# A change to a kernel

A Trainium2 kernel in raw Bass. Each change is traced through the code before it is run; then its result is given, and at the end why.

## The inputs

From the reference program:

~~~python
kernel_name = 'mk_gnn_ffn_d2_gnn_r8_3aae04'
~~~

The reference program's inputs, by name, type and shape:

~~~text
x: float32 [2500, 256]
src: int32 [40000]
dst: int32 [40000]
edge_type_8: int32 [40000]
L0_gnn_W1: float32 [8, 256, 256]
L0_gnn_self_w1: float32 [256, 256]
L0_gnn_b1: float32 [256]
L0_gnn_W2: float32 [8, 256, 256]
L0_gnn_self_w2: float32 [256, 256]
L0_gnn_b2: float32 [256]
L0_ffn_Wg: float32 [8, 256]
L0_ffn_bg: float32 [8]
L0_ffn_W1: float32 [8, 1024, 256]
L0_ffn_b1: float32 [8, 1024]
L0_ffn_W2: float32 [8, 256, 1024]
L0_ffn_b2: float32 [8, 256]
L1_gnn_W1: float32 [256, 256]
L1_gnn_b1: float32 [256]
L1_gnn_W2: float32 [256, 256]
L1_gnn_b2: float32 [256]
L1_gnn_W3: float32 [256, 128]
L1_gnn_b3: float32 [128]
L1_gnn_Wp: float32 [128, 256]
L1_gnn_bp: float32 [256]
L1_ffn_Wr: float32 [256, 8]
L1_ffn_br: float32 [8]
L1_ffn_ln_g: float32 [8, 256]
L1_ffn_ln_b: float32 [8, 256]
L1_ffn_W1: float32 [8, 256, 1024]
L1_ffn_b1: float32 [8, 1024]
L1_ffn_W2: float32 [8, 1024, 256]
L1_ffn_b2: float32 [8, 256]
~~~

## The kernel

This version passes the check below. Parts that the changes do not touch are left out, as marked.

~~~python
from collections import namedtuple
from contextlib import ExitStack, contextmanager
import concourse.bass as bass
from concourse import mybir
F32 = mybir.dt.float32
U32 = mybir.dt.uint32
F16 = mybir.dt.float16
F32R = mybir.dt.float32r
I32 = mybir.dt.int32
ALU = mybir.AluOpType
ACT = mybir.ActivationFunctionType
AX = mybir.AxisListType
P = 128
NODES = 2500
D = 256
KD = D // P
# ... lines 17 to 20 left out
ETILES = -(-EDGES // P)
EFULL = EDGES // P
EREST = EDGES - EFULL * P
ECH = -(-ETILES // P)
ELASTCH = ETILES - (ECH - 1) * P
REL = 8
GROUP = 4
GROUPS = (ETILES + TILES - 1 + TILES * (GROUP - 1)) // GROUP
PLACES = GROUPS * GROUP
# ... lines 30 to 38 left out
NARROWS = NPAD // NARROW
PER = P // NARROW
WINDOW = 6
# ... lines 42 to 48 left out
NODEW = (0, KD * D, 2 * KD * D, 2 * KD * D + KD * D // 2, 2 * KD * D + KD * D // 2 + D)
ACCW = D + 1
E = 8
H = 1024
HC = H // P
HB = H // 512
TOPK = 2
MTILES = (NPAD * TOPK + E * (P - 1)) // P
SLOTS = MTILES * P
W1E = KD * H
UNITW = KD * H
W2E = HC * D
# ... lines 61 to 68 stand in the diff
NEG = -3.0e38
RELW = KD * (REL + 1) * D
# ... lines 71 to 77 stand in the diff
    return not (isinstance(i, int) and i == 0)
class Chain:
    def __init__(self, eng, sem, base=0):
        self.eng, self.sem, self.base, self.n = eng, sem, base, 0
    def __call__(self, ins):
        ins.then_inc(self.sem, 1)
        self.n += 1
        self.eng.wait_ge(self.sem, self.base + self.n)
class Count:
    def __init__(self, sem):
        self.sem, self.base = sem, 0
# ... lines 89 to 91 left out
class Program:
    def __init__(self, nc, a, out, ctx):
        self.nc, self.a, self.out = nc, a, out
        def sb(name, shape, dt=F32):
            return ctx.enter_context(nc.sbuf_tensor(name, shape, dt))
# ... lines 97 to 104 left out
        self.gidx = [sb("gidx_relation", [P, ETILES], U32), sb("gidx_node", [P, ETILES], U32)]
# ... lines 106 to 129 left out
        self.experts_loaded = ctx.enter_context(nc.semaphore("experts_loaded"))
        self.experts_late = ctx.enter_context(nc.semaphore("experts_late"))
        self.gathered = [Count(ctx.enter_context(nc.semaphore(f"gathered{s}"))) for s in range(RINGROWS)]
        self.regathered = [Count(ctx.enter_context(nc.semaphore(f"regathered{s}"))) for s in range(BACKROWS)]
        self.added = [Count(ctx.enter_context(nc.semaphore(f"added_to_rows{s}"))) for s in range(2)]
# ... lines 135 to 137 left out
        self.pace = lambda: None
        def dram(name, shape):
            return nc.dram_tensor(name, shape, F32, kind="Internal").ap()
        self.tab_rel = dram("tab_rel", [NPAD * REL, D])
        self.tab_node = dram("tab_node", [NPAD, D])
        self.tab_half = dram("tab_half", [NPAD, D // 2])
        self.xsum = dram("x_sum", [ROWS, D])
        self.tab_counts = nc.dram_tensor("tab_counts", [TILES, P, NPAD], F16, kind="Internal").ap()
        self.split_weights = dram("split_weights", [(UNITS + LATE) // 2, P, 2 * WE])
# ... lines 147 to 156 left out
    def scoped(self, ctx, name, cols):
        self.scopes += 1
        return ctx.enter_context(self.nc.sbuf_tensor(f"{name}_{self.scopes}", [P, cols], F32))
    @contextmanager
    def relational_memory(self):
        with ExitStack() as ctx:
            halves = self.scoped(ctx, "relation_halves", 2 * RELW + 4 * D)
# ... lines 164 to 184 left out
    def count_memory(self):
        with ExitStack() as ctx:
# ... lines 187 to 193 left out
            turned = f32r("turned", 4 * D)
# ... lines 195 to 214 left out
    def run(self):
        a = self.a
        with self.relational_memory(), self.working():
            self.constants()
            self.edge_layout(self.relational(a["L0_gnn_W1"], a["L0_gnn_self_w1"]))
            self.transform(self.prep_norm, self.relation_groups(), self.tab_rel, halves=True, split=0)
            self.aggregate(self.tab_rel, self.gidx[0], D,
                           self.both(self.relational(a["L0_gnn_W2"], a["L0_gnn_self_w2"], bias=a["L0_gnn_b1"]),
                                     self.gate_weights(a["L0_ffn_WgT"], a["L0_gnn_b2"], self.wsmall[:, 0:D])),
                           0, count=True)
            self.transform(self.prep_sum, self.relation_groups(), self.tab_rel, relu=True, halves=True, split=1, degrees=True,
# ... lines 226 to 232 stand in the diff
            self.statistics(second=True)
            self.transform(self.prep_norm, self.node_groups(0), self.tab_node, halves=True, keep=True)
            for layer in range(3):
                self.node_layer(layer)
        with self.ring_memory():
            with self.working():
# ... lines 239 to 247 stand in the diff
        with self.stage_block() as (block, sem):
            masked = sem("masked")
            @block.gpsimd
            def _(pool):
                nc.gpsimd.memset(self.x[:, (TILES - 1) * D:TILES * D], 0.0)
                nc.gpsimd.memset(self.acc[:, :].rearrange("p (t w) -> p t w", w=ACCW)[:, :, D:ACCW], 0.0)
                nc.gpsimd.iota(self.iota_e[:, :], [[0, TILES], [1, E]], base=-E, channel_multiplier=0,
# ... lines 255 to 265 left out
    def fetch_x(self, sp, loaded):
        x = self.a["x"]
        xv = self.x[:, 0:(TILES - 1) * D].rearrange("p (t d) -> p t d", d=D)
        sp.dma_start(xv, x[0:(TILES - 1) * P, :].rearrange("(t p) d -> p t d", p=P)).then_inc(loaded, 16)
        sp.dma_start(self.x[0:LAST, (TILES - 1) * D:TILES * D], x[(TILES - 1) * P:NODES, :]).then_inc(loaded, 16)
        return 2
    def store_x(self, to):
        def store(sp, stored):
            sp.dma_start(to[0:NPAD, :].rearrange("(t p) d -> p t d", p=P), self.x[:, :].rearrange("p (t d) -> p t d", d=D)).then_inc(stored, 16)
            sp.dma_start(to[NPAD:ROWS, :], self.x[:, 0:D]).then_inc(stored, 16)
            return 2
        return store
    def both(self, *fetches):
        return lambda sp, loaded: sum(f(sp, loaded) for f in fetches)
    def edge_layout(self, fetch):
        nc, a = self.nc, self.a
        W = ECH * P
        with ExitStack() as ctx:
            names = ("dst", "src", "edge_type_8")
            big = self.rest
            at = [big[:, k * W:(k + 1) * W].bitcast(I32) for k in range(5)]
            raw, whole, part = at[0:3], at[3], at[4]
            col = lambda k, n=W: big[:, k:k + n]
            dstf, srcf, bucketf, narrowf, g0, key, low = (col((5 + k) * W) for k in range(7))
# ... lines 290 to 292 left out
            narrows = [col(12 * W + (ECH + 6) * PLACES + 2 * ECH * TILES + k * NARROWS, NARROWS) for k in range(2 * ECH)]
# ... lines 294 to 296 left out
            first, n, groups, base4, end4, valid4, shift, weight, of_bucket = (sc[0:TILES, 6 * ECH + k:6 * ECH + k + 1] for k in range(9))
# ... lines 298 to 305 left out
            (fetched, variance, rooted, x_loaded, padded, loaded, link, numbered, compared, bounded, counted, based, spread_ready, spread,
             keys_ready, turned, chosen, placed, ranked, done) = sem(
# ... lines 308 to 318 left out
            def _(sp):
                sp.wait_ge(padded, 3)
                for r, name in zip(raw, names):
                    full = a[name][0:EFULL * P].rearrange("(t e) -> t e", e=P)
                    for c in range(ECH):
                        k = min(P, EFULL - c * P)
                        sp.dma_start(r[0:k, c * P:(c + 1) * P], full[c * P:c * P + k, :]).then_inc(loaded, 16)
                    k = EFULL - (ECH - 1) * P
                    sp.dma_start(r[k:k + 1, (ECH - 1) * P:(ECH - 1) * P + EREST],
                                 a[name][EFULL * P:EDGES].rearrange("(t e) -> t e", t=1)).then_inc(loaded, 16)
                self.fetch_x(sp, x_loaded)
                sp.wait_ge(fetched, 16 * fetch(sp, fetched))
            @block.vector
            def _(dve):
                step = Chain(dve, link)
                v = nc.vector
                dve.wait_ge(loaded, 16 * 3 * (ECH + 1))
# ... lines 336 to 366 left out
                v.tensor_copy(groups, groups_int).then_inc(counted, 1)
# ... lines 368 to 459 left out
    def small(self, to, of, rows=KD, bias=None, bias_to=None):
        def fetch(sp, loaded):
            sp.dma_start(to.rearrange("p (k o) -> p k o", k=rows), of.rearrange("(k p) o -> p k o", p=P)).then_inc(loaded, 16)
            if bias is not None:
                row = self.bias[:, 0:bias.shape[0]] if bias_to is None else bias_to
                sp.dma_start(row, self.spread(bias)).then_inc(loaded, 16)
            return 1 + (bias is not None)
        return fetch
    def relational(self, of, self_of, bias=None):
        to, own = self.raw[:, 0:KD * REL * D], self.raw[:, KD * REL * D:RELW]
        to, of = to.rearrange("p (k r o) -> p k r o", k=KD, r=REL), of.rearrange("r (k p) o -> p k r o", p=P)
        def fetch(sp, loaded):
            for k in range(KD):
                self.pace()
                sp.dma_start(to[:, k], of[:, k]).then_inc(loaded, 16)
            self.pace()
            return KD + self.small(own, self_of, bias=bias)(sp, loaded)
# ... lines 477 to 481 left out
    def statistics(self, residual=False, second=False, fetch=None):
        nc = self.nc
        x3 = self.x[:, :].rearrange("p (t d) -> p t d", d=D)
        with self.stage_block() as (block, sem):
            link, variance, rooted, first_in, fetched, node_high = sem("link", "variance", "rooted", "first_in", "fetched", "node_high")
# ... lines 487 to 489 left out
            def _(sp):
# ... lines 491 to 504 left out
                sp.wait_ge(fetched, 16 * (n + 1))
# ... lines 506 to 531 left out
            def _(act):
                if second:
                    act.wait_ge(first_in, 16)
                    nc.scalar.activation(self.node_split[0][:, 0:NODEW[1]], self.node_raw[:, 0:NODEW[1]], ACT.Copy).then_inc(node_high, 1)
                self.root(act, variance, rooted)
                if second:
                    act.wait_ge(fetched, 16 * 9)
                    nc.scalar.activation(self.node_split[0][:, NODEW[1]:], self.node_raw[:, NODEW[1]:], ACT.Copy).then_inc(node_high, 1)
# ... lines 540 to 557 left out
    def prep_norm(self, i, s):
# ... lines 559 to 561 left out
    def prep_scaled(self, layer):
        bias, width = self.node_bias(layer), self.node_width(layer)
        def prep(i, s):
# ... lines 565 to 579 left out
    def strip_of(self, eng, layer, b):
        n = layer * TILES + b
        eng.wait_ge(self.strip_in[n % STRIPS], 16 * (n // STRIPS + 1))
# ... lines 583 to 586 left out
    def relation_groups(self):
# ... lines 588 to 595 left out
        groups = [([weights((KD * REL + k) * D, D) for k in range(KD)], D, self_term)]
# ... lines 597 to 608 left out
    def gate_groups(self):
        def put(ps, i, s):
            return self.nc.scalar.activation(self.scratch[:, bass.ds(i * E, E)], ps, ACT.Copy)
        return [([self.wgate[:, k * E:(k + 1) * E] for k in range(KD)], E, put)]
    def transform(self, *what, **how):
        with self.stage_block() as (block, sem):
            program = self.transformation(sem, *what, **how)
            @block.vector
            def _(dve):
                program.vector(dve)
            @block.gpsimd
            def _(pool):
                program.gpsimd(pool)
            @block.tensor
            def _(pe):
                program.tensor(pe)
            @block.scalar
            def _(act):
                program.scalar(act)
# ... lines 628 to 645 stand in the diff
            unit_high, unit_low, part_high, part_low, link, degree, rooted = sem(
                "unit_high", "unit_low", "part_high", "part_low", "link", "degree", "rooted")
            raw, half = ([self.units[k][:, u * UNITW:(u + 1) * UNITW] for u in range(2)] for k in range(2))
        def part(of, g):
            if g == 0:
                return of[:, KD * REL * D:RELW]
            return of[:, 0:KD * REL * D].rearrange("p (k c) -> p k c", k=KD)[:, :, (g - 1) * 512:g * 512]
        def bank(g, i, n):
            return self.ps[2 + (g if ng > 1 else i % 2)][:, 0:n]
        def vector(dve):
            v = nc.vector
            def ready(i):
                if kept and i >= 2:
                    dve.wait_ge(rows_kept, i - 1)
                prep(i, i % 2).then_inc(rows_ready, 1)
            def take(i):
                dve.wait_ge(turned, i + 1)
                if i >= 2:
                    dve.wait_ge(bank_full[ng - 1], i - 1)
                p = psT[i % 2][:, 0:chunks * P]
                if halves:
                    high, low = (r[:, 0:chunks * P] for r in self.row_halves[i % 2])
                    if relu:
                        v.tensor_single_scalar(high, p, 0.0, ALU.max).then_inc(high_ready, 1)
                    else:
                        v.tensor_copy(high, p).then_inc(high_ready, 1)
                    dve.wait_ge(high_ready, i + 1)
                    if relu:
                        v.scalar_tensor_tensor(out=low, in0=p, scalar=0.0, in1=high, op0=ALU.max, op1=ALU.subtract).then_inc(hT_ready, 1)
                    else:
                        v.tensor_tensor(low, p, high, ALU.subtract).then_inc(hT_ready, 1)
                elif relu:
# ... lines 678 to 687 stand in the diff
                                ALU.subtract).then_inc(part_low, 1)
            ready(0)
            if staged:
                low_part(0)
            for i in range(TILES):
                if i + 1 < TILES:
                    ready(i + 1)
                take(i)
# ... lines 696 to 703 stand in the diff
                    v.tensor_tensor(raw[u % 2].bitcast(F32R), raw[u % 2], half[u % 2].bitcast(F32R), ALU.subtract).then_inc(unit_low, 1)
            if degrees:
                counts = self.acc[:, :].rearrange("p (t w) -> p t w", w=ACCW)[:, :, D:ACCW]
                self.inverse_root(dve, Chain(dve, link), self.dinv, counts, 1.0, degree, rooted)
        def gpsimd(pool):
            if x_bias is not None:
                for i in range(TILES):
                    pool.wait_ge(bank_full[0], i + 1)
                    nc.gpsimd.tensor_tensor(self.x_tile(i), self.x_tile(i), x_bias, ALU.add)
            if not keep:
                return
            for i in range(TILES):
                high, low = (self.node_tile(0, i)[:, k * width:(k + 1) * width] for k in range(2))
                pool.wait_ge(bank_free[0], i + 1)
                nc.gpsimd.tensor_tensor(low, self.acc_tile(i, width), high, ALU.subtract)
        def tensor(pe):
            def turn(i):
                pe.wait_ge(rows_ready, i + 1)
                for k in range(chunks):
                    last = nc.tensor.transpose(psT[i % 2][:, k * P:(k + 1) * P], self.hn[i % 2][:, k * P:(k + 1) * P], self.ident[:, :])
                last.then_inc(turned, 1)
            def multiply(i):
                pe.wait_ge(hT_ready, i + 1)
# ... lines 727 to 742 left out
        def scalar(act):
            def load_unit(u):
                act.dma_start(raw[u % 2], self.a["ffn_units"][split * per_split + u]).then_inc(unit_in[u % 2], 16)
            def store_unit(u):
                s, w = u % 2, split * per_split + u
                act.wait_ge(unit_low, u + 1)
                to = self.split_weights[w // 2].rearrange("p (h w c) -> p h w c", h=2, w=2)[:, :, w % 2, :]
                act.dma_start(to[:, 0, :], half[s]).then_inc(unit_stored[s], 16)
                act.dma_start(to[:, 1, :], raw[s]).then_inc(unit_stored[s], 16)
            def unit_step(i):
                u = i // 2
                if i % 2 == 1:
                    if 0 <= u - 1 < per_split:
                        store_unit(u - 1)
                    if u < per_split:
                        act.wait_ge(unit_in[u % 2], 16 * (u // 2 + 1))
                        nc.scalar.activation(half[u % 2].bitcast(F32R), raw[u % 2], ACT.Copy).then_inc(unit_high, 1)
                elif 2 <= u < per_split:
                    act.wait_ge(unit_stored[u % 2], 32 * (u // 2))
                    load_unit(u)
            if staged:
                for u in range(2):
# ... lines 765 to 772 stand in the diff
                    nc.scalar.activation(self.acc_tile(i), self.hn[i % 2][:, :], ACT.Copy).then_inc(rows_kept, 1)
                for g, (_, n, put) in enumerate(groups):
                    if staged and g == 1 and i >= 2:
                        act.wait_ge(stored[i % 2], i // 2 * 16)
                    act.wait_ge(bank_full[g], i + 1)
                    last = put(bank(g, i, n), i, i % 2)
# ... lines 779 to 786 stand in the diff
                for s in range(2):
                    act.wait_ge(unit_stored[s], 32 * (per_split // 2))
            if degrees:
                self.root(act, degree, rooted)
        def sync(sp):
            fetches = fetch(sp, fetched) if fetch is not None else 0
            if keep:
# ... lines 794 to 797 left out
            if fetches:
                sp.wait_ge(fetched, 16 * fetches)
            if table is None:
                return
            if kept:
                for s in range(2):
                    sp.wait_ge(rows_kept, TILES // 2 * (s + 1))
# ... lines 805 to 810 left out
            for i in range(TILES):
# ... lines 812 to 816 left out
                else:
                    sp.dma_start(table[i * P:(i + 1) * P, :], self.acc_tile(i, width)).then_inc(stored[i % 2], 16)
# ... lines 819 to 821 left out
    def aggregate(self, table, gidx, width, fetch, split, count=False):
# ... lines 823 to 825 left out
        with self.stage_block() as (block, sem):
            onehot_ready, landed, consumed, summed, added, ones_set, fetched, unit_high, unit_low = sem(
# ... lines 828 to 830 left out
            unit_in, unit_stored = sem("unit_in", "unit_stored")
            strip_stored = [sem(f"strip_stored{s}") for s in range(2)]
            raw, high = self.late_unit
# ... lines 834 to 840 left out
            narrows = NARROWS // 2
            per_split = LATE // 2
# ... lines 843 to 848 left out
            def _(sp):
                def land(t):
                    sp.wait_ge(gathered[t % RINGROWS], before[t % RINGROWS] + 16 * (t // RINGROWS + 1))
                    sp.sem_inc(landed, 1 if t < ETILES - 1 else GROUP)
                def consume(m):
                    end = sp.value_load(self.last_group[0:1, m:m + 1], min_val=1, max_val=GROUPS)
                    sp.wait_ge(summed, end)
                    sp.sem_inc(consumed, 1)
# ... lines 857 to 859 left out
                def pace():
                    for _ in range(PACE):
                        consume(next(batches))
# ... lines 863 to 869 left out
                if n > 0:
                    sp.wait_ge(fetched, 16 * n)
            @block.scalar
            def _(act):
                def load_unit(u):
                    act.dma_start(raw, self.a["ffn_units"][first_unit + u]).then_inc(unit_in, 16)
                def store_unit(u):
                    w = first_unit + u
                    act.wait_ge(unit_low, u + 1)
                    to = self.split_weights[w // 2].rearrange("p (h w c) -> p h w c", h=2, w=2)[:, :, w % 2, :]
                    act.dma_start(to[:, 0, :], high).then_inc(unit_stored, 16)
                    act.dma_start(to[:, 1, :], raw).then_inc(unit_stored, 16)
                def take_counts(k):
# ... lines 883 to 886 left out
                    for g in range(2):
                        to = strips[b % 2][:, g * (NPAD // 2):(g + 1) * (NPAD // 2)].rearrange("p (g c) -> p g c", c=P)
                        nc.scalar.activation(to[:, :, q * NARROW:(q + 1) * NARROW],
                                             self.ps[BANKS + k % 2 * 2 + g][:, 0:half].rearrange("p (g c) -> p g c", c=NARROW),
                                             ACT.Copy).then_inc(bank_out, 1)
                    if q == PER - 1:
                        act.wait_ge(bank_out, 2 * (k + 1))
                        act.dma_start(self.tab_counts[split * narrows // PER + b], strips[b % 2]).then_inc(strip_stored[b % 2], 16)
                load_unit(0)
# ... lines 896 to 902 stand in the diff
                        load_unit(u + 1)
                for u in range(narrows // (LATESTEP // 2), per_split):
                    store_unit(u)
                act.wait_ge(unit_stored, 32 * per_split)
                for s in range(2):
                    act.wait_ge(strip_stored[s], 16 * (narrows // PER // 2))
            @block.gpsimd
            def _(pool):
                for t in range(ETILES):
                    s = t % RINGROWS
                    if t >= RINGROWS and t % GROUP == 0:
                        pool.wait_ge(consumed, (t - RINGROWS) // GROUP + 1)
                    nc.gpsimd.indirect_dma_start(rows[:, s * wide:s * wide + width], None, table,
                                                 bass.IndirectOffsetOnAxis(ap=gidx[:, t:t + 1], axis=0)).then_inc(gathered[s], 16)
            @block.vector
            def _(dve):
# ... lines 919 to 926 left out
                def add(g):
                    at = dve.value_load(self.bucket[0:1, g:g + 1], min_val=0, max_val=(TILES - 1) * ACCW)
# ... lines 929 to 933 left out
                def split_unit(u):
                    dve.wait_ge(unit_in, 16 * (u + 1))
                    nc.vector.tensor_copy(high.bitcast(F32R), raw).then_inc(unit_high, 1)
                    dve.wait_ge(unit_high, u + 1)
                    nc.vector.tensor_tensor(raw.bitcast(F32R), raw, high.bitcast(F32R), ALU.subtract).then_inc(unit_low, 1)
                def count_hots(k):
                    v, n = nc.vector, split * narrows + k
                    at = dve.value_load(self.window[0:1, n:n + 1], min_val=0, max_val=ETILES - WINDOW)
                    if k >= 2:
                        dve.wait_ge(count_full, (k - 1) * WINDOW)
                    low = self.src_low[:, bass.ds(at, WINDOW)].rearrange("p (s c) -> p s c", c=1).broadcast_to([P, WINDOW, P])
                    v.tensor_tensor(src_hots[k % 2].rearrange("p (s c) -> p s c", s=WINDOW), places_low, low, ALU.is_equal).then_inc(src_hot, 1)
# ... lines 946 to 969 left out
            def _(pe):
# ... lines 971 to 982 left out
                for g in range(GROUPS):
# ... lines 984 to 988 left out
                    pe.sem_inc(self.gate, 1)
# ... lines 990 to 996 left out
    def gathering(self, sem, table, width):
        nc = self.nc
        gidx, rows = self.gidx[1], self.rows
        onehot_ready, landed, consumed, summed, added = sem("onehot_ready", "landed", "consumed", "summed", "added")
        gathered, before = [g.sem for g in self.regathered], [g.base for g in self.regathered]
        for s, g in enumerate(self.regathered):
            g.base += 16 * len(range(s, ETILES, BACKROWS))
        def sync(sp):
            def land(t):
                sp.wait_ge(gathered[t % BACKROWS], before[t % BACKROWS] + 16 * (t // BACKROWS + 1))
                sp.sem_inc(landed, 1 if t < ETILES - 1 else GROUP)
            for t in range(BACKROWS - GROUP):
                land(t)
            for m in range(BATCHES):
                end = sp.value_load(self.last_group[0:1, m:m + 1], min_val=1, max_val=GROUPS)
                sp.wait_ge(summed, end)
                sp.sem_inc(consumed, 1)
                for t in range((m - 1) * GROUP + BACKROWS, min(m * GROUP + BACKROWS, ETILES)):
                    land(t)
        def gpsimd(pool):
            for t in range(ETILES):
# ... lines 1018 to 1020 left out
                nc.gpsimd.indirect_dma_start(rows[:, s * width:(s + 1) * width], None, table,
                                             bass.IndirectOffsetOnAxis(ap=gidx[:, t:t + 1], axis=0)).then_inc(gathered[s], 16)
        def vector(dve):
# ... lines 1024 to 1033 left out
            for g in range(GROUPS):
                if g + HOTROWS - 1 < GROUPS:
                    onehots(g + HOTROWS - 1)
                at = dve.value_load(self.bucket[0:1, g:g + 1], min_val=0, max_val=(TILES - 1) * ACCW)
# ... lines 1038 to 1057 left out
    def node_layer(self, layer):
# ... lines 1059 to 1062 left out
        chunks = width // P
        weights = self.node_weights(layer + 1)
        groups = self.project_groups() if final else self.node_groups(layer + 1)
# ... lines 1066 to 1070 left out
        with self.stage_block() as (block, sem):
            gather = self.gathering(sem, self.node_table(layer), width)
            move = self.transformation(sem, self.prep_scaled(layer), groups, None if final else self.node_table(layer + 1), relu=True,
                                       chunks=chunks, halves=True)
# ... lines 1075 to 1094 left out
            def _(act):
# ... lines 1096 to 1106 left out
                def turned_high(b):
# ... lines 1108 to 1110 left out
                    nc.scalar.activation(self.row_halves[b % 2][0][:, 0:width], self.hT[b % 2][:, 0:width], ACT.Copy).then_inc(high_ready, 1)
# ... lines 1112 to 1130 left out
            def _(dve):
# ... lines 1132 to 1137 left out
                def whole_row(b):
# ... lines 1139 to 1141 left out
                    v.scalar_tensor_tensor(out=self.hn[b % 2][:, 0:width], in0=psD[b % 2][:, 0:width], scalar=self.dinv[:, b:b + 1],
                                           in1=self.low_sum[b % 2][:, 0:width], op0=ALU.mult, op1=ALU.add).then_inc(rows_ready, 1)
                def turned_low(b):
# ... lines 1145 to 1151 left out
                    dve.wait_ge(high_ready, b + 1)
                    v.tensor_tensor(low[:, 0:width], whole[:, 0:width], high[:, 0:width], ALU.subtract).then_inc(turned_ready, 1)
                def next_low(b):
# ... lines 1155 to 1162 left out
                    high, low = (self.node_tile(layer + 1, b)[:, k * wide:(k + 1) * wide] for k in range(2))
                    v.scalar_tensor_tensor(out=low, in0=psM[b % 2][:, 0:wide], scalar=self.dinv[:, b:b + 1], in1=high,
                                           op0=ALU.mult, op1=ALU.subtract).then_inc(row_done, 1)
# ... lines 1166 to 1176 left out
                with self.when(dve, False):
                    gather.vector(dve)
                    move.vector(dve)
                    if final:
# ... lines 1181 to 1183 left out
                        x_bias = self.wsmall[:, D:2 * D].rearrange("p (t d) -> p t d", t=1).broadcast_to([P, TILES, D])
                        v.tensor_tensor(x3, x3, x_bias, ALU.add)
            @block.tensor
            def _(pe):
                def dense(b, tiles):
                    to = psD[b % 2][:, 0:2 * width]
                    if tiles[0] == 0:
                        if b >= 2:
                            pe.wait_ge(rows_ready, b - 1)
# ... lines 1193 to 1202 left out
                def turn(b):
                    pe.wait_ge(rows_ready, b + 1)
                    if b >= 2:
                        pe.wait_ge(whole_ready, chunks * (b - 1))
# ... lines 1207 to 1228 left out
                with self.when(pe, False):
                    gather.tensor(pe)
                    move.tensor(pe)
    @contextmanager
    def when(self, eng, exact):
# ... lines 1234 to 1270 stand in the diff
        names = ("eq", "oh1", "oh2", "m2nd", "both", "tot", "sa", "sb", "excl", "pos")
        eq, oh1, oh2, rest, both, tot, sa, sb_, excl, pos = (sc[:, (k + 1) * n:(k + 2) * n] for k in range(len(names)))
        L = sc[:, 0:n]
        at = (len(names) + 1) * n
        m1, m2, i1, i2, t1, t2 = (sc[:, at + k * TILES:at + (k + 1) * TILES] for k in range(6))
        at += 6 * TILES
        nt, ea, eb, ts, gb = (sc[:, at + k * E:at + (k + 1) * E] for k in range(5))
        at += 5 * E
        ni = sc[:, at:at + E].bitcast(I32)
        row = [sc[0:1, at + E + k * MTILES:at + E + (k + 1) * MTILES] for k in range(2)]
        g3 = lambda t: t.rearrange("p (t e) -> p t e", e=E)
        over = lambda t: t.rearrange("p (t o) -> p t o", o=1).broadcast_to([P, TILES, E])
        per = lambda t: t.rearrange("p (o e) -> p o e", o=1).broadcast_to([P, TILES, E])
# ... lines 1284 to 1287 left out
        at = 2 * TILES * width + TILES * MTILES
        number, hi, lo, where = (self.x[:, at + k * TILES:at + (k + 1) * TILES] for k in range(4))
        spare, empty, found = self.x[:, at + 4 * TILES:at + 4 * TILES + 1], eqh[:, 0:MTILES], eqh[:, MTILES:2 * MTILES]
        lows = [self.slots[:, u * half * P:(u + 1) * half * P] for u in range(2)]
        with self.stage_block() as (block, sem):
            link, loaded, bias_in, to_exp, exp_done, masked, ranked, numbered, low_ready, unit_done = sem(
                "link", "loaded", "bias_in", "to_exp", "exp_done", "masked", "ranked", "numbered", "low_ready", "unit_done")
# ... lines 1295 to 1300 left out
            def _(sp):
                sp.dma_start(gb, self.spread(self.a[("L0_ffn_bg", "L1_ffn_br")[m]])).then_inc(loaded, 16)
                for e in range(RING):
                    self.fetch_bias(sp, m, e, bias_in)
# ... lines 1305 to 1313 stand in the diff
                act.wait_ge(to_exp, 1)
                if m == 0:
                    nc.scalar.activation(t1, t1, ACT.Exp).then_inc(exp_done, 1)
                else:
                    nc.scalar.activation(L, L, ACT.Exp).then_inc(exp_done, 1)
            @block.vector
            def _(dve):
# ... lines 1321 to 1328 left out
                dve.wait_ge(loaded, 16)
                step(v.tensor_tensor(g3(L), g3(L), per(gb), ALU.add))
                if m == 1:
                    step(v.tensor_reduce(m1, g3(L), AX.X, ALU.max))
                    v.tensor_tensor(g3(L), g3(L), over(m1), ALU.subtract).then_inc(to_exp, 1)
# ... lines 1334 to 1342 left out
                if m == 0:
                    v.tensor_tensor(t1, m2, m1, ALU.subtract).then_inc(to_exp, 1)
# ... lines 1345 to 1421 left out
    def fetch_bias(self, eng, m, e, loaded):
        s = e % RING
        row = self.a[f"L{m}_ffn_b12"][e:e + 1, :].to_broadcast([P, BIASW])
        eng.dma_start(self.acc[:, s * BIASW:(s + 1) * BIASW], row).then_inc(loaded, 16)
    def expert_norm(self):
        return [self.hn[0][:, k * E * KD:(k + 1) * E * KD] for k in range(2)]
    def experts(self, m, to):
# ... lines 1429 to 1432 left out
        with ExitStack() as memory, self.stage_block() as (block, sem):
            halves = self.scoped(memory, "halves", SLOTCOLS)
# ... lines 1435 to 1447 left out
            x_turned, x_step, xT_ready, h_full, h_ready, h_turned, g_ready, hT_ready, y_full, y_summed, y_ready = sem(
                "x_turned", "x_step", "xT_ready", "h_full", "h_ready", "h_turned", "g_ready", "hT_ready", "y_full", "y_summed", "y_ready")
            expert_ready, refilled = sem("expert_ready", "refilled")
            x_steps = 3 if affine else 1
            def expert(eng, i):
                return eng.value_load(self.texp[0:1, bass.ds(i, 1)], min_val=0, max_val=E - 1)
            def weights(slot, half, at, n):
                return self.big[:, bass.ds(slot * WE + (half * RING * WE + at), n)].bitcast(F32R)
            @block.sync
# ... lines 1457 to 1465 stand in the diff
                    sp.sem_inc(self.gate, 1)
                    self.load_split(sp, e, m * (E - RING) + e - RING, refilled)
                    self.fetch_bias(sp, m, e, refilled)
                    sp.wait_ge(refilled, 32 * (e + 1 - RING))
                    sp.sem_inc(expert_ready, 1)
            @block.gpsimd
            def _(pool):
                def gather(i):
                    if i >= XROWS:
                        pool.wait_ge(x_turned, i - XROWS + 1)
                    nc.gpsimd.indirect_dma_start(xin[i % XROWS], None, self.tab_node,
# ... lines 1477 to 1492 left out
            def _(pe):
# ... lines 1494 to 1504 left out
                def up(i, e):
                    slot = e % RING
                    pe.wait_ge(expert_ready, e + 1)
                    pe.sem_inc(self.gate, 1)
                    pe.wait_ge(xT_ready, i + 1)
                    for b in range(HB):
                        for k in range(KD):
                            last = products(psH[b][:, :], [x[:, k * P:(k + 1) * P] for x in (xT_high, xT_low)], slot,
                                            k * H + b * 512, 512, k == 0, k == KD - 1)
                    last.then_inc(h_full, 1)
                def turn_h(i):
                    pe.wait_ge(h_ready, i + 1)
                    for c in range(HC):
                        last = nc.tensor.transpose(psG[c // 4][:, (c % 4) * P:(c % 4 + 1) * P], h[:, c * P:(c + 1) * P], self.ident[:, :])
                    last.then_inc(h_turned, 1)
                def down(i, e):
                    slot = e % RING
                    for c in range(HC):
                        if c % (HC // 2) == 0:
                            pe.wait_ge(hT_ready, i * 2 + (1 + c // (HC // 2)))
# ... lines 1525 to 1531 stand in the diff
                up(0, owner[0])
                turn_x(1)
                turn_h(0)
                for i in range(1, MTILES):
# ... lines 1536 to 1544 left out
            def _(dve):
                def take_x(i):
                    e = expert(dve, i) if affine else None
                    dve.wait_ge(x_turned, i + 1)
                    if affine:
                        for k in range(KD):
                            nc.vector.tensor_scalar(xT[:, k * P:(k + 1) * P], psX[:, k * P:(k + 1) * P], lng[:, bass.ds(e * KD + k, 1)],
                                                    lnb[:, bass.ds(e * KD + k, 1)], ALU.mult, ALU.add).then_inc(x_step, 1)
# ... lines 1553 to 1556 left out
                    nc.vector.tensor_tensor(xT_low, whole, xT_high, ALU.subtract).then_inc(xT_ready, 1)
                def take_low(i):
                    for b in range(2):
                        dve.wait_ge(g_ready, i * 2 + (b + 1))
                        nc.vector.tensor_tensor(hT_low[:, b * 512:(b + 1) * 512], hT[:, b * 512:(b + 1) * 512],
                                                hT_high[:, b * 512:(b + 1) * 512], ALU.subtract).then_inc(hT_ready, 1)
# ... lines 1563 to 1577 left out
                dve.sem_inc(y_summed, 1)
# ... lines 1579 to 1591 left out
            def _(act):
# ... lines 1593 to 1599 left out
                def scale_y(i):
# ... lines 1601 to 1604 left out
                    nc.scalar.activation(yout[s], ysum[s], ACT.Copy, scale=self.wslot[:, i:i + 1]).then_inc(y_ready, 1)
# ... lines 1606 to 1610 left out
def kernel(**inputs):
# ... lines 1612 to 1615 left out
    arrays = {k: given[k] for k in (
# ... lines 1617 to 1619 left out
    arrays["L0_ffn_WgT"] = given["L0_ffn_Wg"].T
    arrays["L0_ffn_W1t"] = given["L0_ffn_W1"].transpose(0, 2, 1)
    arrays["L0_ffn_W2t"] = given["L0_ffn_W2"].transpose(0, 2, 1)
    arrays["L1_ffn_W1t"] = given["L1_ffn_W1"]
    arrays["L1_ffn_W2t"] = given["L1_ffn_W2"]
    for m in range(2):
        arrays[f"L{m}_ffn_b12"] = np.concatenate([given[f"L{m}_ffn_b1"], given[f"L{m}_ffn_b2"]], axis=1)
    arrays["L1_gnn_bT"] = np.concatenate([given[f"L1_gnn_b{k}"].reshape(-1, P).T for k in (1, 2, 3)], axis=1)
# ... lines 1628 to 1638 stand in the diff
    out = nc.dram_tensor("out", (ROWS, D), F32, kind="ExternalOutput").ap()
    build(nc, a, out)
    r = run_bass_kernel_spmd(nc, [{f"in_{k}": v for k, v in arrays.items()}], core_ids=[0])
    return r.results[0]["out"][0:NODES]
~~~

## The check

Each version is built for the chip and then run in the instruction-level simulator with its race detector on. The run must end, and the outputs must be finite and agree with the reference within bounds. A version can fail by a data race, a semaphore race, a deadlock, NaN or inf, wrong values, a read of memory that it has not written, or a refusal by the build. The simulator fills memory that was never written with NaN and refuses most reads of bytes that still belong to an earlier tile.

## Change 1, to the kernel above

~~~diff
--- before.py
+++ after.py
@@ -61,8 +61,8 @@
 WE = W1E + W2E
 RING = E // 2
 UNITS = 2 * (E - RING) * 2
-LATE = RING * 2
-LATESTEP = 24
+LATE = 2 * RING * 2
+LATESTEP = 12
 BIASW = H + D
 ROWS = NPAD + P
 EPS = 1e-5
@@ -71,7 +71,6 @@
 SCRATCH = 4 * D + H
 SLOTCOLS = max(HOTROWS * GROUP * P, 2 * H + 2 * D)
 PACE = 3
-PIECE = 1024
 SET = 36
 Programs = namedtuple("Programs", "vector gpsimd tensor scalar sync freed")
 def later(i):
@@ -226,7 +225,7 @@
                            x_bias=self.wsmall[:, 0:D])
         with self.ring_memory():
             with self.working():
-                self.aggregate(self.tab_rel, self.gidx[0], D, self.first_experts(0), 1)
+                self.aggregate(self.tab_rel, self.gidx[0], D, lambda sp, loaded: 0, 1)
                 self.mixture(0)
             self.experts(0, self.xsum)
         with self.working(), self.count_memory():
@@ -239,9 +238,8 @@
                 self.mixture(1)
             self.experts(1, self.out)
     def mixture(self, m):
-        self.statistics(residual=m == 0, fetch=self.first_split if m else None)
-        self.transform(self.prep_norm, self.gate_groups(), self.tab_node, kept=True, fetch=self.store_x((self.xsum, self.out)[m]),
-                       experts=0 if m == 0 else None)
+        self.statistics(residual=m == 0, fetch=lambda eng: self.first_split(eng, m))
+        self.transform(self.prep_norm, self.gate_groups(), self.tab_node, kept=True, fetch=self.store_x((self.xsum, self.out)[m]))
         self.route(m)
     def constants(self):
         nc = self.nc
@@ -628,18 +626,17 @@
             @block.sync
             def _(sp):
                 program.sync(sp)
-    def transformation(self, sem, prep, groups, table, relu=False, chunks=KD, halves=False, kept=False, fetch=None, experts=None, keep=False, split=None, degrees=False, x_bias=None):
+    def transformation(self, sem, prep, groups, table, relu=False, chunks=KD, halves=False, kept=False, fetch=None, keep=False, split=None, degrees=False, x_bias=None):
         nc = self.nc
         ng = len(groups)
         width = groups[-1][1]
         staged = table is self.tab_rel
         deep = 2 if ng == 1 else 1
         psT = self.ps[0:2]
-        rows_ready, turned, hT_ready, high_ready, rows_kept, fetched, weights_high = sem(
-            "rows_ready", "turned", "hT_ready", "high_ready", "rows_kept", "fetched", "weights_high")
+        rows_ready, turned, hT_ready, high_ready, rows_kept, fetched = sem(
+            "rows_ready", "turned", "hT_ready", "high_ready", "rows_kept", "fetched")
         stored = [sem(f"stored{s}") for s in range(2)]
         bank_full, bank_free = ([sem(f"{n}{g}") for g in range(ng)] for n in ("bank_full", "bank_free"))
-        pieces = RING * WE // PIECE
         per_split = UNITS // 2
         if staged:
             unit_in, unit_stored = ([sem(f"{n}{s}") for s in range(2)] for n in ("unit_in", "unit_stored"))
@@ -678,10 +675,6 @@
                     v.tensor_single_scalar(self.hT[i % 2][:, 0:chunks * P], p, 0.0, ALU.max).then_inc(hT_ready, 1)
                 else:
                     v.tensor_copy(self.hT[i % 2][:, 0:chunks * P], p).then_inc(hT_ready, 1)
-            def low_piece(n):
-                if n < pieces:
-                    dve.wait_ge(weights_high, n + 1)
-                    v.tensor_tensor(self.low_of(n).bitcast(F32R), self.low_of(n), self.high_of(n), ALU.subtract)
             def low_part(g):
                 dve.wait_ge(part_high, g + 1)
                 v.tensor_tensor(part(self.relw[1], g).bitcast(F32R), part(self.raw, g), part(self.relw[0], g).bitcast(F32R),
@@ -696,8 +689,6 @@
                 if staged and i == 0:
                     for g in range(1, ng):
                         low_part(g)
-                if experts is not None and i:
-                    low_piece(i - 1)
                 if staged and i % 2 == 0 and 2 <= i < 2 * per_split + 2:
                     u = i // 2 - 1
                     dve.wait_ge(unit_high, u + 1)
@@ -765,8 +756,6 @@
                     load_unit(u)
                 for g in range(ng):
                     nc.scalar.activation(part(self.relw[0], g).bitcast(F32R), part(self.raw, g), ACT.Copy).then_inc(part_high, 1)
-            if experts is not None:
-                act.wait_ge(self.experts_loaded, 16 * 2 * RING * (experts + 1))
             for i in range(TILES):
                 if kept:
                     act.wait_ge(rows_ready, i + 1)
@@ -779,8 +768,6 @@
                     if keep:
                         last = nc.scalar.activation(self.node_tile(0, i)[:, 0:n], bank(g, i, n), ACT.Identity, scale=self.dinv[:, i:i + 1])
                     last.then_inc(bank_free[g], 1)
-                if experts is not None and i < pieces:
-                    nc.scalar.activation(self.high_of(i), self.low_of(i), ACT.Copy).then_inc(weights_high, 1)
                 if staged:
                     unit_step(i)
             if staged:
@@ -896,7 +883,7 @@
                 for k in range(narrows):
                     take_counts(k)
                     u = k // (LATESTEP // 2)
-                    if k % (LATESTEP // 2) == LATESTEP // 2 - 4 and u < per_split:
+                    if k % (LATESTEP // 2) == LATESTEP // 2 - 3 and u < per_split:
                         store_unit(u)
                     if k % (LATESTEP // 2) == LATESTEP // 2 - 1 and u + 1 < per_split:
                         act.wait_ge(unit_stored, 32 * (u + 1))
@@ -1234,37 +1221,15 @@
         uncounted = eng.value_load(self.uncounted[0:1, 0:1], min_val=0, max_val=1)
         with eng.If(uncounted == (0 if exact else 1)):
             yield
-    def high(self, slot, n=WE):
-        return self.big[:, slot * WE:slot * WE + n].bitcast(F32R)
-    def low(self, slot):
-        return self.big[:, (RING + slot) * WE:(RING + slot + 1) * WE]
-    def high_of(self, n):
-        at = n % (WE // PIECE) * PIECE
-        return self.high(n // (WE // PIECE))[:, at:at + PIECE]
-    def low_of(self, n):
-        at = n % (WE // PIECE) * PIECE
-        return self.low(n // (WE // PIECE))[:, at:at + PIECE]
-    def fetch_expert(self, eng, m, e, loaded):
-        a, pre, to = self.a, f"L{m}_ffn_", self.low(e % RING)
-        self.pace()
-        eng.dma_start(to[:, 0:W1E].rearrange("p (k h) -> p k h", k=KD), a[pre + "W1t"][e].rearrange("(k p) h -> p k h", p=P)).then_inc(loaded, 16)
-        self.pace()
-        eng.dma_start(to[:, W1E:WE].rearrange("p (c d) -> p c d", c=HC), a[pre + "W2t"][e].rearrange("(c p) d -> p c d", p=P)).then_inc(loaded, 16)
     def load_split(self, eng, e, n, loaded):
         to = self.big[:, :].rearrange("p (h s w) -> p s h w", h=2, s=RING)[:, e % RING]
         eng.dma_start(to, self.split_weights[n].rearrange("p (h w) -> p h w", h=2)).then_inc(loaded, 16)
-    def first_split(self, eng):
+    def first_split(self, eng, m):
         for e in range(RING // 2):
-            self.load_split(eng, e, UNITS // 2 + e, self.experts_loaded)
-    def second_split(self, eng):
+            self.load_split(eng, e, UNITS // 2 + (1 - m) * RING + e, self.experts_loaded)
+    def second_split(self, eng, m):
         for e in range(RING // 2, RING):
-            self.load_split(eng, e, UNITS // 2 + e, self.experts_late)
-    def first_experts(self, m):
-        def fetch(eng, _=None):
-            for e in range(RING):
-                self.fetch_expert(eng, m, e, self.experts_loaded)
-            return 0
-        return fetch
+            self.load_split(eng, e, UNITS // 2 + (1 - m) * RING + e, self.experts_late)
     def route(self, m):
         nc, n = self.nc, TILES * E
         sc = self.scratch
@@ -1305,9 +1270,8 @@
                 if m == 1:
                     for to, name in zip(self.expert_norm(), ("L1_ffn_lngT", "L1_ffn_lnbT")):
                         sp.dma_start(to, self.a[name]).then_inc(bias_in, 16)
-                if m == 1:
-                    self.second_split(sp)
-                    sp.wait_ge(self.experts_loaded, 16 * (2 * RING + RING // 2))
+                self.second_split(sp, m)
+                sp.wait_ge(self.experts_loaded, 16 * (m + 1) * (RING // 2))
                 sp.wait_ge(bias_in, 16 * (RING + 2 * m))
             @block.scalar
             def _(act):
@@ -1457,9 +1421,8 @@
             def _(sp):
                 for s in range(XROWS):
                     sp.wait_ge(x_in[s], x_before[s] + 16)
-                if m == 1:
-                    sp.wait_ge(self.experts_late, 16 * (RING // 2))
-                    sp.sem_inc(expert_ready, RING // 2)
+                sp.wait_ge(self.experts_late, 16 * (m + 1) * (RING // 2))
+                sp.sem_inc(expert_ready, RING // 2)
                 for e in range(RING, E):
                     end = sp.value_load(self.texp[0:1, MTILES + e - RING:MTILES + e - RING + 1], min_val=1, max_val=MTILES + 1)
                     sp.wait_ge(y_summed, end)
@@ -1525,7 +1488,7 @@
                         last = products(psY[i % 2][:, 0:D], [x[:, c * P:(c + 1) * P] for x in (hT_high, hT_low)], slot,
                                         W1E + c * D, D, c == 0, c == HC - 1)
                     last.then_inc(y_full, 1)
-                pe.sem_inc(expert_ready, RING if m == 0 else RING // 2)
+                pe.sem_inc(expert_ready, RING // 2)
                 pe.sem_inc(y_full, 1)
                 owner = [expert(pe, 0), expert(pe, 1)]
                 turn_x(0)
@@ -1628,11 +1591,12 @@
     for k, name in (("g", "L1_ffn_ln_g"), ("b", "L1_ffn_ln_b")):
         arrays[f"L1_ffn_ln{k}T"] = given[name].reshape(E, KD, P).transpose(2, 0, 1).reshape(P, E * KD)
     units = []
-    for m, e in [(m, e) for m in range(2) for e in range(RING, E)] + [(1, e) for e in range(RING)]:
+    for m, e in [(m, e) for m in range(2) for e in range(RING, E)] + [(m, e) for m in (1, 0) for e in range(RING)]:
         units.append(arrays[f"L{m}_ffn_W1t"][e].reshape(KD, P, H).transpose(1, 0, 2).reshape(P, UNITW))
         units.append(arrays[f"L{m}_ffn_W2t"][e].reshape(HC, P, D).transpose(1, 0, 2).reshape(P, UNITW))
     arrays["ffn_units"] = np.stack(units)
-    del arrays["L1_ffn_W1t"], arrays["L1_ffn_W2t"]
+    for m in range(2):
+        del arrays[f"L{m}_ffn_W1t"], arrays[f"L{m}_ffn_W2t"]
     arrays = {k: np.ascontiguousarray(v) for k, v in arrays.items()}
     nc = bacc.Bacc("TRN2", target_bir_lowering=False, num_devices=1)
     a = {k: nc.dram_tensor(f"in_{k}", v.shape, mybir.dt.from_np(v.dtype), kind="ExternalInput").ap() for k, v in arrays.items()}
~~~

### Trace

1. The hunks in order.
 - Constants: `LATE` goes 8 to 16 (`RING` = 4, `UNITS` = 16) and `LATESTEP` 24 to 12; `PIECE` goes. This touches DRAM `split_weights` and the unit schedule of `aggregate`.
 - `run`: the second `aggregate` fetches nothing.
 - `mixture`: both layers pass `first_split(eng, m)`, and `experts=` goes.
 - `transformation`: `weights_high`, `low_piece`, the ScalarE copies and the `experts_loaded` wait go.
 - `aggregate`, ScalarE: the store offset goes from step-4 to step-3.
 - `high`, `low`, `high_of`, `low_of`, `fetch_expert` and `first_experts` go; the split loaders take `m`.
 - `route`: `second_split` runs for both layers, and the `experts_loaded` total changes.
 - `experts`: the `experts_late` wait and the `expert_ready` increments change.
 - Host: `ffn_units` gets (0, 0..3) appended, and the layer 0 weight arrays are dropped too.

2. Sizes and indices. `split_weights` has (16+16)//2 = 16 entries. The host makes 4+4+4+4 = 16 experts, so 32 units. Entries 0..7 are experts 4..7 of both layers, 8..11 are layer 1 experts 0..3, and 12..15 are layer 0 experts 0..3. The loader reads `UNITS // 2 + (1 - m) * RING + e`: 8+e for m=1 and 12+e for m=0. Both match. `W1E` = 2*1024 = 2048 and `W2E` = 8*256 = 2048, so each unit is `UNITW` = 2048. The DRAM growth takes no SBUF.

3. Are entries 12..15 written before `mixture(0)` loads them? The `first_unit` line is left out. With `per_split` = `LATE // 2` = 8, two aggregates have to cover units 16..31. ScalarE ends each with `act.wait_ge(unit_stored, 32 * per_split)`, which is 256. If each unit is stored once, 256 is eight full stores and the loads are safe. That condition needs the loop run by hand.

4. How many trips has `for k in range(narrows)`? `TILES` = 20 for 2500 nodes, so `NPAD` = 2560, and `narrows = NARROWS // 2`. The line for `NARROW` is left out. `take_counts` places 1280/128 = 10 source tiles times `NARROW` columns in one bank. A bank holds 512 fp32, per the Trainium skill's PSUM page, so `NARROW` is at most 51. A divisor of 128 makes it 32 or less.
 At 32, `NARROWS` = 80, `narrows` = 40 and `PER` = 4. At 16, `narrows` = 80.
 The schedule favours 32. ScalarE divides by `LATESTEP // 2` in count steps, which reads as one count step per two edge groups with `LATESTEP` counted in groups. The VectorE lines that would confirm it are left out. The old code also carries a tail of stores, which has work at 40 (40//12 = 3, so unit 3) and none at 80 (80//12 = 6, above 4).

5. The old schedule at 40, to test that reading. Step is 12 and `per_split` is 4. Stores fall at k = 8, 20, 32 for units 0, 1, 2. Loads fall at k = 11, 23, 35 for units 1, 2, 3. The tail `range(3, 4)` stores unit 3. Every unit is loaded once and stored once, and `unit_stored` ends at 32*4 = 128. The count is consistent.

6. The new schedule at 40. Step is 6 and `per_split` is 8.
 - `load_unit(0)` stands before the loop.
 - k=3: u=0, 3 == 6-3, so `store_unit(0)`. k=5: wait `unit_stored` 32, `load_unit(1)`.
 - k=9: `store_unit(1)`. k=11: wait 64, `load_unit(2)`.
 - Middle, k=21: `store_unit(3)`. k=23: wait 128, `load_unit(4)`.
 - k=33: `store_unit(5)`. k=35: wait 192, `load_unit(6)`.
 - Last, k=39: 39//6 = 6 and 39%6 = 3, so `store_unit(6)`.
 - `load_unit(7)` needs k%6 == 5 with u=6, which is k=41. The loop stops at 39.
 
 The tail is `range(40 // 6, 8)` = 6, 7.

7. What does the tail do? `store_unit(6)` runs a second time. Its `act.wait_ge(unit_low, 7)` is already met. It sends two more DMAs over the same DRAM ranges as the k=39 store, with no wait between them. The Trainium skill says two DMAs of one queue are not ordered in completion, so this is an unordered write over a write, of equal bytes. It also adds 32 surplus to `unit_stored`.
 `store_unit(7)` then waits `unit_low >= 8`. Its increment comes from `split_unit(7)`, which first does `dve.wait_ge(unit_in, 16 * (u + 1))` = 128. `unit_in` gets 16 per load from loads 0..6 only, so it stops at 112. No printed line loads unit 7 later. ScalarE never passes, and VectorE never passes either if its left-out schedule reaches `split_unit(7)`. The block cannot end.

8. Could `narrows` = 80 rescue it? Then the last store is at k=45 and the last load at k=41, and the tail `range(13, 8)` is empty, so all closes. In that case the old store of unit 3 was at k=44 and its split on a cadence of `LATESTEP` groups. Eighty counts at one per two groups need 160 groups, while 4*24 = 96 groups cover four units. With `LATESTEP` in groups, 40 counts take about 80 groups and fit beside 96; 80 counts do not. The inference for 40 stands, though the `NARROW` line is unseen.

9. Remaining places. `experts_loaded`: each `first_split` is 2 DMAs = 32, and `route` waits 16*(m+1)*2 = 32, then 64. This closes. `experts_late` is likewise 32 then 64, and slots 2 and 3 are covered.
 `expert_ready`: PE adds 2 itself and SyncE adds 2 after the late wait, so `up` for expert 3 (wait 4) needs both. Refills add one each, for 8 at the end.
 
10. Removed work. `high_of`/`low_of` made the split on chip. `load_split` now brings both halves by `(h s w)`, the layout that `weights(slot, half, at, n)` reads. The second `aggregate` has n = 0, so the `fetched` wait is skipped, and `batches` is then consumed in lines left out. `weights_high` had its only waiter in `low_piece`, removed with it. The deleted host arrays were read by `fetch_expert`, also removed.

11. Weighing. The layer indices and the new semaphore totals close. The fault is the unit schedule in `aggregate`: eight units at six count steps each need 48 steps against 40, and the tail stores without loading. The double store of unit 6 is an unordered pair of identical DRAM writes and comes slightly earlier. The missing load of unit 7 stops ScalarE on every schedule. The forecast is a hang in the first `aggregate`, with a DRAM race report as the alternative and a pass only if `NARROW` is smaller than inferred.

Verdict before the run: it deadlocks (chance of passing: 19 in 100).

### Result

The version failed with a data race.

~~~text
RaceCondition: Single-core race (core 0)
WRITE(split_weights) without proper synchronization with prior op WRITE(split_weights) that updates set1_15 to 208, but this WRITE only waited on set1_15 >= 192 since its last clear or decrement (4 increments before that are not counted). Both are SDMA packets (numbered per (queue, engine) ring, over the whole run, in the order their producers registered them): prior is packets on HWDGE queue of Activation (qActDynamicHW) engines 0,1,2,3,4,5,6,7,8,9,10,11,12,13,14,15 (#53 on engine 0); current is packets on HWDGE queue of Activation (qActDynamicHW) engines 0,1,2,3,4,5,6,7,8,9,10,11,12,13,14,15 [cut]
Prior Instruction I-3380 : ACT DMACopy wait:S[set1_8]>=7 out=[dt.float32@split_weights_set+11534336:[[8192, 128], [1, 2048]]] in=[dt.float32@relation_rest_2_set+18528:[[22528, 128], [1, 2048]]] queue=qActDynamicHW mode=Copy oob_is_err=True cce_op=AluOpType.bypass single_packet=False ant_dge_precooked=True  update:S[set1_15]+=16
Current Instruction I-3383 : ACT DMACopy wait:S[set1_8]>=7 out=[dt.float32@split_weights_set+11534336:[[8192, 128], [1, 2048]]] in=[dt.float32@relation_rest_2_set+18528:[[22528, 128], [1, 2048]]] queue=qActDynamicHW mode=Copy oob_is_err=True cce_op=AluOpType.bypass single_packet=False ant_dge_precooked=True  update:S[set1_15]+=16
~~~

## Trying a fix

Steps 6 and 7 found this: the store of unit 6 at k=39 takes `unit_stored` (`set1_15`) to 208 and 224, and the tail stores unit 6 again behind only the earlier wait for 192. A repair needs one store of unit 6 and a load of unit 7.

~~~diff
--- before.py
+++ after.py
@@ -889,5 +889,7 @@
                         act.wait_ge(unit_stored, 32 * (u + 1))
                         load_unit(u + 1)
-                for u in range(narrows // (LATESTEP // 2), per_split):
+                for u in range(narrows // (LATESTEP // 2) + 1, per_split):
+                    act.wait_ge(unit_stored, 32 * u)
+                    load_unit(u)
                     store_unit(u)
                 act.wait_ge(unit_stored, 32 * per_split)
~~~

The tail now covers unit 7 alone. It waits for 224, which is seven full stores, loads `raw`, and stores after `unit_low` reaches 8, so `unit_in` ends at 128 and `unit_stored` at 256. Units 0 to 6 keep the schedule of the failing version. The risk is the left-out VectorE schedule: `split_unit(7)` has to be reached, likely at a group past 84, and must not stand before work that the last counts need. Chance of passing: 77 in 100.

The patched version passed the check.

The run confirms that one store of unit 6 and the added load and store of unit 7 close the block; the patched version was not run on a chip. The patch cures the fault and keeps the whole change. Its wait for 224 orders only the reuse of `raw` and `high`. Unit 7 is loaded and stored after the last count step, beside none of them. The new start `+ 1` suits 40 and 6: with the old 12 it would skip unit 3.

## Why change 1 failed

The deciding rule is in the message, and the Trainium skill's DMA page agrees: two DMA writes issued on one queue need not land in order, and where both write the same bytes the later one has to wait for the completion of the earlier one. Before the change the tail's first unit, 40 // 12 = 3, had been loaded at k=35 and not yet stored, since its store place, k=44, lies past the loop.

The second fault has a plain rule: a wait needs as many increments as it counts. The two writes carry equal bytes, so their order alone would change no byte of `split_weights`. The second store's 32 surplus increments would matter once unit 7 is loaded and stored: the last wait, for 256, could then pass before the store of unit 7 has landed. A chip would still hang (not run): `store_unit(7)` needs `unit_low` at 8, while `split_unit(7)` needs `unit_in` at 128 and seven loads give 112.

The trace in hindsight. Steps 6 and 7 found the pair: "`store_unit(6)` runs a second time". Step 11 went wrong. It wrote that the double store "comes slightly earlier" and still forecast "a hang in the first `aggregate`, with a DRAM race report as the alternative". It let equal bytes and a certain hang outrank the race. The check lists a data race as a failure without regard to the values written. The second store needs only `unit_low >= 7`, already met, so it is issued before `store_unit(7)` can block. The order of the tail, 6 then 7, showed this before the run.

The inference of 40 count steps in steps 4 and 8 is borne out by the message: the same unit is written twice after a wait for 192. The second fault of the trace, unit 7 never loaded, was mended together with the first in the patched version, so no run showed it alone.

To carry over. When constants of a load/store schedule change, run the loop and its tail together and check that each unit is loaded and stored exactly once. If a repeated unordered DMA write comes before a blocked wait, forecast the race, even when the bytes are equal.
